# A change to a kernel

A Trainium2 kernel in raw Bass. Each change is traced through the code before it is run; then its result is given, and at the end why.

## The inputs

The reference program's inputs, by name, type and shape:

~~~text
L0_attn_x: float32 [4, 512, 256]
L0_attn_pre_norm_w: float32 [256]
L0_attn_w_a: float32 [256, 256]
L0_attn_w_i: float32 [256, 256]
L0_attn_w_v: float32 [256, 256]
L0_attn_out_proj_w: float32 [256, 256]
L0_attn_decay_bias: float32 [256]
L0_attn_ffn_norm_w: float32 [256]
L0_attn_w_gate_up: float32 [256, 2048]
L0_attn_w_down: float32 [1024, 256]
L0_ffn_w_router: float32 [256, 8]
L0_ffn_w_fc: float32 [8, 256, 256]
L0_ffn_w_proj: float32 [8, 256, 256]
~~~

## The kernel

This version passes the check below. Parts that the changes do not touch are left out, as marked.

~~~python
import concourse.bass as bass
from concourse import mybir
from contextlib import ExitStack
ALU = mybir.AluOpType
ACT = mybir.ActivationFunctionType
F32 = mybir.dt.float32
F32R = mybir.dt.float32r
F16 = mybir.dt.float16
BF16 = mybir.dt.bfloat16
I32 = mybir.dt.int32
U32 = mybir.dt.uint32
AX = mybir.AxisListType
P = 128
# ... lines 14 to 17 left out
GAIN_MIN = 1e-4
LOW = -3.0e38
KB = 1024
class Chain:
    def __init__(self, eng, sem):
        self.eng, self.sem, self.n = eng, sem, 0
    def step(self, ins):
        ins.then_inc(self.sem, 1)
        self.n += 1
        self.eng.wait_ge(self.sem, self.n)
def recurrent_moe_block(nc, x, pre_norm_w, w_a, w_i, w_v, out_proj_w, decay_bias, ffn_norm_w,
                        w_gate_up, w_down, w_router, w_fc, w_proj, out):
    B, S, D = x.shape
    E = w_router.shape[1]
    FF = w_down.shape[0]
    K = D // P
    J = S // P
    T = B * J
# ... lines 36 to 41 left out
    NB = (TOP * T * P - E) // P + E
# ... lines 43 to 49 left out
    with ExitStack() as ctx:
        def sem(name):
            return ctx.enter_context(nc.semaphore(name))
# ... lines 53 to 56 left out
        def room(size):
            at = top[0]
# ... lines 59 to 62 left out
        def put(name, shape, dt=F32, at=None):
            size = SIZE[dt]
            for n in shape[1:]:
                size *= n
            at = room(size) if at is None else at
            return nc.alloc_sbuf_tensor_at(name, shape, dt, offset=ORIGIN + at)
        pre_w, ffn_w, bias = put("pre_w", [P, K]), put("ffn_w", [P, K]), put("bias", [P, K])
        ident, ones = put("ident", [P, P]), put("ones", [P, P])
        before, ones_bf = put("before", [P, P], BF16), put("ones_bf", [P, P], BF16)
# ... lines 72 to 80 left out
        stats, mv = put("stats", [P, T, 6]), put("mv", [P, T, 2])
        tv, rn1, nb1, negm = put("tv", [P, T]), put("rn1", [P, T]), put("nb1", [P, T]), put("negm", [P, T])
# ... lines 83 to 96 left out
        Wpj_hi_at, Wpj_lo_at = room(16 * KB), room(16 * KB)
        Wpj = halves("Wpj", [P, E, K, D], Wpj_hi_at, Wpj_lo_at)
        Waiv_at = Wpj_lo_at
        Waiv = halves("Waiv", [P, K, 3 * D], Waiv_at, Waiv_at + 6 * KB)
        Wo = put("Wo", [P, K, D])
        hT = [(put(f"hT{u}_hi", [P, K, S], F32R, at), put(f"hT{u}_lo", [P, K, S], F32R, at + 4 * KB))
              for u, at in enumerate((Wpj_hi_at, Wpj_hi_at + 8 * KB))]
        slot_at = [room(8 * KB) for _ in range(3)]
        dec = [put(f"dec{b}", [P, K, S], F32, slot_at[b % 3]) for b in range(B)]
        gi = [put(f"gi{b}", [P, K, S], F32, slot_at[b % 3] + 4 * KB) for b in range(B)]
        cum_at = room(4 * KB)
        cum = put("cum", [P, K, S], F32, cum_at)
        X = [put(f"X{b}", [P, J, D]) for b in range(B)]
        h2T_at = [room(8 * KB), slot_at[1]]
        h2T = [(put(f"h2T{u}_hi", [P, K, S], F32R, at), put(f"h2T{u}_lo", [P, K, S], F32R, at + 4 * KB))
# ... lines 112 to 119 stand in the diff
        moe_at = room(20 * KB - 256)
        at_lane = put("at_lane", [P, TOP * T, P], F16, moe_at)
        zero = put("zero", [P, ROW], F32, moe_at)
        id_block = put("id_block", [P, TOP * T, NB + 1], F16, moe_at + 8 * KB)
        h2_first = put("h2_first", [P, J, D], F32, moe_at + 8 * KB + 2560)
        junk_first = put("junk_first", [P, J, D], BF16, moe_at + 8 * KB + 2560)
        over = [moe_at + 12 * KB + 2560]
        def small(name, shape, dt=F32):
# ... lines 128 to 130 left out
            at = over[0]
            over[0] = (at + size + 31) // 32 * 32
            return put(name, shape, dt, at)
# ... lines 134 to 146 left out
        assert over[0] <= moe_at + 20 * KB - 256
        over = [Wpj_lo_at + 12 * KB]
        at_block = small("at_block", [P, TOP * T, NB + 1], F16)
        past, expert_f = small("past", [P, NB + 1, E]), small("expert_f", [P, NB + 1])
        assert over[0] <= Wpj_lo_at + 16 * KB
# ... lines 152 to 156 left out
        yb = [small(f"yb{u}", [P, D]) for u in range(YB)]
        assert over[0] <= moe_at + 20 * KB - 256
        h2 = [h2_first] + [put("h2", [P, J, D], F32, cum_at)] * (B - 1)
        junk = [junk_first] + [put("junk", [P, J, D], BF16, cum_at)] * (B - 1)
        ps = ctx.enter_context(nc.psum_tensor("ps", [P, 8, 512], F32))
# ... lines 162 to 168 stand in the diff
        xT_done, hT_hi, hT_split, xhT_copied = sem("xT_done"), sem("hT_hi"), sem("hT_split"), sem("xhT_copied")
        logit_done, logit_copied = sem("logit_done"), sem("logit_copied")
        q2_ready, q_ready = sem("q2_ready"), sem("q_ready")
        zero_row, zero_stored = sem("zero_row"), sem("zero_stored")
        x_copied = sem("x_copied")
        aiv_done, a_ready, ig_ready, iv_ready = sem("aiv_done"), sem("a_ready"), sem("ig_ready"), sem("iv_ready")
        square_ready, sqrt_ready, signal_ready, rec_ready = (sem("square_ready"), sem("sqrt_ready"),
                                                             sem("signal_ready"), sem("rec_ready"))
        o_done, x1_done, ssq_ready, rn2_ready = sem("o_done"), sem("x1_done"), sem("ssq_ready"), sem("rn2_ready")
        h2_ready, h2T_done, h2T_hi, h2T_split = sem("h2_ready"), sem("h2T_done"), sem("h2T_hi"), sem("h2T_split")
        gap_ready, prob_ready, w_tok_ready, w_tok_stored = (sem("gap_ready"), sem("prob_ready"), sem("w_tok_ready"),
                                                            sem("w_tok_stored"))
        both_ready, count_done, count_taken = sem("both_ready"), sem("count_done"), sem("count_taken")
        block_ready, lane_ready = sem("block_ready"), sem("lane_ready")
        slots_done, routed, experts_ready = sem("slots_done"), sem("routed"), sem("experts_ready")
        g_done, u_done, sg_ready, gu_ready = sem("g_done"), sem("u_done"), sem("sg_ready"), sem("gu_ready")
        gu_hi, gu_split, down_done, down_added = sem("gu_hi"), sem("gu_split"), sem("down_done"), sem("down_added")
        gu_split_pool = sem("gu_split_pool")
        acc_added = [sem(f"acc_added{b}") for b in range(B)]
        xg_loaded = [sem(f"xg_loaded{u}") for u in range(XG)]
        t1_done, xg_hi, xg_split = sem("t1_done"), sem("xg_hi"), sem("xg_split")
        fc_done, relu_done, act_ready = sem("fc_done"), sem("relu_done"), sem("act_ready")
        t2_done, a_hi, a_split = sem("t2_done"), sem("a_hi"), sem("a_split")
        pj_done, p_ready, y_ready = sem("pj_done"), sem("p_ready"), sem("y_ready")
        y_added = [sem(f"y_added{u}") for u in range(2)]
        out_ready, out_stored = sem("out_ready"), sem("out_stored")
        def rows(w):
            return w.rearrange("(k p) n -> p k n", p=P)
        pieces = []
# ... lines 198 to 205 left out
        FFN_FIRST, FFN_ALL = 6, len(pieces)
# ... lines 207 to 210 left out
        ALL = len(pieces)
        UNDER_SCAN, UNDER_ROUTING = ALL - 4, ALL - 1
        w_loaded = [sem(f"w_loaded{n}") for n in range(ALL)]
        TX, LOGIT = 0, 7
        T1, T2, FC, PJ = 2, 3, 6, 7
        DOWN = 4
# ... lines 217 to 220 left out
        FIRST = 4
# ... lines 222 to 233 left out
        def gu_bank(d):
            if d < FIRST:
                return 2 * ((d + 1) % 2)
            return 0 if d <= LAST else 2 * ((d - LAST) % 2)
# ... lines 238 to 288 left out
        def _(pe):
# ... lines 290 to 294 left out
            def transpose_tokens(src, bank, done):
                for k in range(K):
                    for j in range(J):
                        last = nc.tensor.transpose(ps[:, bank + k, j * P:(j + 1) * P],
# ... lines 299 to 305 left out
            def logits(c):
                pe.wait_ge(xhT_copied, c + 1)
                if c == 0:
                    pe.wait_ge(router_loaded, 16)
                for j in range(J):
                    t = J * c + j
                    for k in range(K):
                        last = nc.tensor.matmul(ps[:, LOGIT, t * E:(t + 1) * E], xhT[c % 2][:, k, j * P:(j + 1) * P],
                                                Wr[:, k, :], start=k == 0, stop=k == K - 1)
                last.then_inc(logit_done, 1)
            def aiv(b, n):
                what, r = n // 2, n % 2
                if n == 0:
                    pe.wait_ge(hT_split, K * (b + 1))
                    if b == 0:
                        pe.wait_ge(w_lo, 3)
                p = 6 * b + n - 5
                if p >= 0:
                    pe.wait_ge(*rec_taken(p // 6, p % 6))
                if (b, n) == (B - 1, 1):
                    pe.wait_ge(count_taken, 1)
                col = what * D + r * P
                for m, (l, h) in enumerate(PRODUCTS):
                    for k in range(K):
                        last = product(ps[:, rec_bank(b, n), :], Waiv[l][:, k, col:col + P], hT[b % 2][h][:, k, :],
                                       m + k == 0, m == 2 and k == K - 1)
                last.then_inc(aiv_done, 1)
            def output_projection(b, side):
# ... lines 334 to 340 left out
                for j in (2 * side, 2 * side + 1):
                    for k in range(K):
                        last = nc.tensor.matmul(ps[:, side, (j % 2) * D:(j % 2 + 1) * D],
                                                dec[b][:, k, j * P:(j + 1) * P], Wo[:, k, :], start=k == 0, stop=k == K - 1)
                last.then_inc(o_done, 1)
            def transpose_h2(b, k):
                if k == 0:
                    pe.wait_ge(h2_ready, b + 1)
                    if b == 0:
                        pe.wait_ge(x1_done, J)
                    else:
                        pe.wait_ge(*[(gu_ready, d + 1) for d in TURN if TURN[d] == b][0])
                for j in range(J):
                    last = nc.tensor.transpose(ps[:, k, j * P:(j + 1) * P], h2[b][:, j, k * P:(k + 1) * P], ident[:, :])
                last.then_inc(h2T_done, 1)
            def count():
# ... lines 357 to 360 left out
                nc.tensor.matmul(ps[:, 7, 0:E * T], ones_bf[:, :], bothv, start=True, stop=True).then_inc(count_done, 1)
            def slots():
                pe.wait_ge(a_ready, K * B)
                for k in range(TOP):
                    pe.wait_ge(block_ready, k + 1)
                    pe.wait_ge(lane_ready, 2 * k + 2)
                    for n in range(k * T, (k + 1) * T):
                        last = nc.tensor.matmul(ps[:, 6, 0:NB + 1], at_lane[:, n, :], id_block[:, n, :],
                                                start=n == 0, stop=n == TOP * T - 1)
                last.then_inc(slots_done, 1)
            def gate_up(d, side, part=None):
                b, m = divmod(d, M)
                if side == 0 and part in (None, 0):
                    if m == 0:
                        pe.wait_ge(h2T_split, K * (b + 1))
                    if b == 0 and m in (0, 4):
                        pe.wait_ge(w_lo, FFN_FIRST if m == 0 else FFN_ALL)
                    if d == 0:
                        pe.wait_ge(ig_ready, K * B)
                    if d - 1 in PROJECT:
                        pe.wait_ge(x1_done, J * (PROJECT[d - 1] + 1))
# ... lines 382 to 389 left out
                lo, hi = (0, len(steps)) if part is None else (3 * part, 3 * part + 3)
                for n in range(lo, hi):
                    l, h, k = steps[n]
                    last = product(ps[:, gu_bank(d) + side, :], Wgu[l][:, k, col:col + P], h2T[b % 2][h][:, k, :],
                                   n == 0, n == len(steps) - 1, part is not None)
                if hi == len(steps):
                    last.then_inc(g_done if side == 0 else u_done, 1)
            def down(d, js=range(J)):
                b, m = divmod(d, M)
                if js[0] == 0:
# ... lines 400 to 402 left out
                    if m == 0 and b == 0:
                        pe.wait_ge(iv_ready, K * B)
                for j in js:
                    for n, (l, h) in enumerate(PRODUCTS):
                        last = product(ps[:, DOWN + j // 2, (j % 2) * D:(j % 2 + 1) * D],
                                       guT[d % 2][l][:, j * P:(j + 1) * P], Wd[h][:, m, :],
                                       m == 0 and j % 2 == 0 and n == 0, m == M - 1 and n == 2, True)
                if js[-1] == J - 1:
                    last.then_inc(down_done, 1)
# ... lines 412 to 415 left out
            for n in range(4):
                aiv(0, n)
            transpose_x(1)
            aiv(0, 4)
            aiv(0, 5)
            logits(0)
# ... lines 422 to 453 stand in the diff
            expert = {}
            def load_experts(i):
                n = min(XG, NB - i)
                regs = sets[i // XG % 2][:n]
                pe.reg_load(regs, expert_u[0:1, i:i + n])
                for v, reg in enumerate(regs):
                    expert[i + v] = pe.snap(reg, min_val=0, max_val=E - 1)
            def block_transpose(bank, src, done):
                for k in range(K):
                    last = nc.tensor.transpose(ps[:, bank, k * P:(k + 1) * P], src[:, k * P:(k + 1) * P], ident[:, :])
                last.then_inc(done, 1)
            def layer(bank, lhs, w, v, done):
                for n, (l, h) in enumerate(PRODUCTS):
                    for k in range(K):
                        last = product(ps[:, bank, 0:D], lhs[l][:, k, :], w[h][:, v, k, :],
                                       n + k == 0, n == 2 and k == K - 1)
                last.then_inc(done, 1)
            def expert_in(i):
                if i < NB:
                    pe.wait_ge(xg_loaded[i % XG], 16 * (i // XG + 1))
                    if i:
                        pe.wait_ge(xg_split, i)
                    else:
                        pe.wait_ge(gu_ready, FIRST - 1)
# ... lines 478 to 484 stand in the diff
                    else:
                        pe.wait_ge(count_taken, 1)
                    layer(PJ, aT[i % 2], Wpj, expert[i - 2], pj_done)
            def expert_out(i):
                if 0 <= i - 1 < NB:
                    pe.wait_ge(act_ready, i)
                    if i - 1:
                        pe.wait_ge(a_split, i - 1)
                    block_transpose(T2, act_e[(i - 1) % 2], t2_done)
                if i < NB:
                    pe.wait_ge(xg_split, i + 1)
                    if i:
# ... lines 497 to 503 stand in the diff
                    mine = blocks_of(d)
                    for v, i in enumerate(mine):
                        if i % XG == 0:
                            load_experts(i)
# ... lines 508 to 543 left out
        def _(act):
            A = nc.scalar
            def weights_hi(n):
                if n == UNDER_SCAN:
                    act.wait_ge(aiv_done, 6 * B)
                act.wait_ge(w_loaded[n], 16)
                A.activation(pieces[n][1][0], pieces[n][1][2], ACT.Copy).then_inc(w_hi, 1)
            def normalise_x(c):
                act.wait_ge(rstd_ready, c + 1)
                for j in range(J):
                    t = J * c + j
                    last = A.activation(X[c][:, j, :], X[c][:, j, :], ACT.Identity, scale=rn1[:, t:t + 1],
                                        bias=nb1[:, t:t + 1])
                last.then_inc(xh_ready, 1)
            def store_xh(c):
                act.wait_ge(xh_ready, c + 1)
                act.dma_start(xh_t[c], X[c][:, :, :]).then_inc(xh_stored[c], 16)
            def split_h(c):
                act.wait_ge(xT_done, c + 1)
                if c == 0:
                    act.wait_ge(small_loaded, 48)
                if c >= 2:
                    act.wait_ge(aiv_done, 6 * (c - 1))
                for k in range(K):
                    A.activation(hT[c % 2][0][:, k, :], ps[:, TX + k, :], ACT.Copy,
                                 scale=pre_w[:, k:k + 1]).then_inc(hT_hi, 1)
            def copy_xh(c):
                act.wait_ge(hT_split, K * (c + 1))
                if c >= 2:
                    act.wait_ge(logit_done, c - 1)
                A.activation(xhT[c % 2][:, :, :], ps[:, TX:TX + 2, :], ACT.Copy).then_inc(xhT_copied, 1)
            def decay(b, r):
                act.wait_ge(aiv_done, 6 * b + r + 1)
                if b == 3:
                    act.wait_ge(o_done, 2)
                A.activation(dec[b][:, r, :], ps[:, rec_bank(b, r), :], ACT.Sigmoid, bias=bias[:, r:r + 1]).then_inc(a_ready, 1)
# ... lines 580 to 595 stand in the diff
                    act.wait_ge(x1_done, J * b + j + 1)
                    last = A.activation(junk[b][:, j, :], X[b][:, j, :], ACT.Square, accum_out=ssq[:, J * b + j:J * b + j + 1])
                last.then_inc(ssq_ready, 1)
            def normalise(b):
                act.wait_ge(rn2_ready, b + 1)
                for j in range(J):
                    last = A.activation(h2[b][:, j, :], X[b][:, j, :], ACT.Copy, scale=rn2[:, J * b + j:J * b + j + 1])
                last.then_inc(h2_ready, 1)
            def split_h2(b):
                if b >= 2:
                    act.wait_ge(u_done, M * (b - 1))
                for k in range(K):
                    act.wait_ge(h2T_done, K * b + k + 1)
                    A.activation(h2T[b % 2][0][:, k, :], ps[:, k, :], ACT.Copy,
                                 scale=ffn_w[:, k:k + 1]).then_inc(h2T_hi, 1)
            def probabilities():
                act.wait_ge(gap_ready, 1)
                for k, sign in enumerate((1.0, -1.0)):
                    A.activation(prob[:, k, :], gap[:, :], ACT.Sigmoid, scale=sign).then_inc(prob_ready, 1)
            def gate(d):
                act.wait_ge(g_done, d + 1)
                if d >= 2:
# ... lines 618 to 624 stand in the diff
                    act.wait_ge(down_done, d - 1)
                if d < 2:
                    act.wait_ge(logit_done, B)
                A.activation(guT[d % 2][0][:, :], gu[d % 2][:, :], ACT.Copy).then_inc(gu_hi, 1)
            flat = "p k n -> p (k n)"
            def block_in(i):
                act.wait_ge(t1_done, i + 1)
                if i >= 2:
                    act.wait_ge(fc_done, i - 1)
                A.activation(xgT[i % 2][0][:, :, :].rearrange(flat), ps[:, T1, 0:D], ACT.Copy).then_inc(xg_hi, 1)
            def block_y(i):
# ... lines 636 to 639 left out
                A.activation(yb[i % YB][:, :], ps[:, PJ, 0:D], ACT.Copy,
                             scale=p_slot[:, i % 4:i % 4 + 1]).then_inc(y_ready, 1)
            def block_middle(i):
# ... lines 643 to 645 left out
                A.activation(aT[i % 2][0][:, :, :].rearrange(flat), ps[:, T2, 0:D], ACT.Copy).then_inc(a_hi, 1)
            def block_relu(i):
# ... lines 648 to 650 left out
                A.activation(act_e[i % 2][:, :], ps[:, FC, 0:D], ACT.Relu).then_inc(relu_done, 1)
# ... lines 652 to 655 left out
            for n in range(3):
                weights_hi(n)
            normalise_x(0)
            store_xh(0)
            normalise_x(1)
            split_h(0)
            copy_xh(0)
# ... lines 663 to 675 stand in the diff
            copy_xh(2)
            store_xh(3)
            input_gate(1, 0)
# ... lines 679 to 704 stand in the diff
                gate(d)
                split_gu(d)
                if d < 3:
                    weights_hi(UNDER_SCAN + d)
            weights_hi(ALL - 1)
            for d in range(FIRST, B * M):
                if d <= LAST:
                    for v, i in enumerate(blocks_of(d)):
                        block_in(i)
                        if v == 0 and d > FIRST:
# ... lines 715 to 717 left out
                        if v == 0:
                            gate(d)
# ... lines 720 to 734 left out
                if d in PROJECT or d in TURN:
# ... lines 736 to 740 left out
                    if d in TURN:
                        split_h2(TURN[d])
        @block.vector
        def _(dve):
            chain = Chain(dve, dve_chain)
            V = nc.vector
            def statistics(c):
                dve.wait_ge(x_loaded[c], 16)
                for t in range(J * c, J * (c + 1)):
                    last = V.bn_stats(stats[:, t, :], X[c][:, t % J, :])
                chain.step(last)
                for t in range(J * c, J * (c + 1)):
                    last = V.bn_aggr(mv[:, t, :], stats[:, t, :])
                chain.step(last)
# ... lines 755 to 760 stand in the diff
                    V.scalar_tensor_tensor(out=hT[c % 2][1][:, k, :], in0=ps[:, TX + k, :], scalar=pre_w[:, k:k + 1],
                                           in1=hT[c % 2][0][:, k, :].bitcast(F32), op0=ALU.mult,
                                           op1=ALU.subtract).then_inc(hT_split, 1)
            def scales():
                chain.step(V.tensor_scalar(q2[:, :], mv[:, :, 1], LN_EPS, None, ALU.add))
                chain.step(V.reciprocal(qt[:, :], q2[:, :]))
                chain.step(V.tensor_tensor(qt[:, :], qt[:, :], mv[:, :, 1], ALU.mult))
                V.tensor_scalar(q2[:, :], qt[:, :], RMS_EPS, None, ALU.add).then_inc(q2_ready, 1)
            def gated_value(b, r):
                dve.wait_ge(ig_ready, K * b + r + 1)
                dve.wait_ge(aiv_done, 6 * b + 5 + r)
                V.tensor_tensor(gi[b][:, r, :], gi[b][:, r, :], ps[:, rec_bank(b, 4 + r), :], ALU.mult).then_inc(iv_ready, 1)
# ... lines 773 to 779 stand in the diff
                dve.wait_ge(signal_ready, K * (2 if b == 1 else b) + r + 1)
                if b >= 2:
                    dve.wait_ge(h2T_done, K * b)
                chain.step(V.tensor_scalar(dec[b][:, r, :], dec[b][:, r, :], DECAY_MIN, None, ALU.max))
                chain.step(V.tensor_tensor_scan(cum[:, r, :], restart[:, :], dec[b][:, r, :], 0.0, ALU.max, ALU.mult))
            def recur(b, r):
                chain.step(V.scalar_tensor_tensor(out=gi[b][:, r, :], in0=cum[:, r, :], scalar=1.0, in1=gi[b][:, r, :],
                                                  op0=ALU.min, op1=ALU.mult))
                V.tensor_tensor_scan(dec[b][:, r, :], dec[b][:, r, :], gi[b][:, r, :], 0.0,
                                     ALU.mult, ALU.add).then_inc(rec_ready, 1)
            def add_residual(b, side):
# ... lines 791 to 793 left out
                for j in (2 * side, 2 * side + 1):
                    V.scalar_tensor_tensor(out=X[b][:, j, :], in0=X[b][:, j, :], scalar=q[:, J * b + j:J * b + j + 1],
                                           in1=ps[:, side, (j % 2) * D:(j % 2 + 1) * D],
                                           op0=ALU.mult, op1=ALU.add).then_inc(x1_done, 1)
            def split_h2(b):
                for k in range(K):
                    dve.wait_ge(h2T_hi, K * b + k + 1)
                    V.scalar_tensor_tensor(out=h2T[b % 2][1][:, k, :], in0=ps[:, k, :], scalar=ffn_w[:, k:k + 1],
                                           in1=h2T[b % 2][0][:, k, :].bitcast(F32), op0=ALU.mult,
                                           op1=ALU.subtract).then_inc(h2T_split, 1)
            def take_logits():
                dve.wait_ge(logit_done, B)
                ins = V.tensor_copy(logit[:, :, :], ps[:, LOGIT, 0:T * E].rearrange("p (t e) -> p t e", e=E))
                ins.then_inc(logit_copied, 1)
            def top_two():
                dve.wait_ge(logit_copied, 1)
                te = [P, T, E]
                rank_te = rank8[:, None, :].to_broadcast(te)
                work = logit
                for k in range(TOP):
                    chain.step(V.tensor_reduce(best[:, k, :], work[:, :, :], AX.X, ALU.max))
                    chain.step(V.tensor_tensor(tmp[:, :, :], work[:, :, :], best[:, k, :, None].to_broadcast(te),
                                               ALU.is_equal))
                    chain.step(V.tensor_tensor(tmp[:, :, :], tmp[:, :, :], rank_te, ALU.mult))
                    chain.step(V.tensor_reduce(first[:, k, :], tmp[:, :, :], AX.X, ALU.max))
                    chain.step(V.tensor_tensor(mask[:, k, :, :], rank_te, first[:, k, :, None].to_broadcast(te),
                                               ALU.is_equal))
                    if k == 0:
                        chain.step(V.scalar_tensor_tensor(out=lg2[:, :, :], in0=mask[:, 0, :, :], scalar=LOW,
                                                          in1=logit[:, :, :], op0=ALU.mult, op1=ALU.add))
                        work = lg2
                V.tensor_tensor(both[:, :, :].rearrange("p e t -> p t e"), mask[:, 0, :, :], mask[:, 1, :, :],
                                ALU.add).then_inc(both_ready, 1)
                dve.wait_ge(q_ready, 1)
                chain.step(V.tensor_tensor(gap[:, :], best[:, 0, :], best[:, 1, :], ALU.subtract))
                V.tensor_tensor(gap[:, :], gap[:, :], q[:, :], ALU.mult).then_inc(gap_ready, 1)
# ... lines 830 to 840 left out
            def place_tokens():
# ... lines 842 to 851 left out
                for k in range(TOP):
                    last = V.tensor_tensor(picked[:, k, :, :], mask[:, k, :, :],
# ... lines 854 to 862 left out
            def blocks(k):
                tb = [P, T, NB + 1]
                mine = slice(k * T, (k + 1) * T)
                chain.step(V.tensor_tensor(at_block[:, mine, :], lane16[:, None, 0:NB + 1].to_broadcast(tb),
                                           hi_f[:, mine, None].to_broadcast(tb), ALU.is_equal))
                V.tensor_tensor(id_block[:, mine, :], at_block[:, mine, :],
                                token[:, :, None].to_broadcast(tb), ALU.mult).then_inc(block_ready, 1)
            def lanes(part):
                if part == 0:
                    dve.wait_ge(zero_stored, 48)
                n = TOP * T // 4
                mine = slice(part * n, (part + 1) * n)
                V.tensor_tensor(at_lane[:, mine, :], lane16[:, None, :].to_broadcast([P, n, P]),
                                lo_f[:, mine, None].to_broadcast([P, n, P]), ALU.is_equal).then_inc(lane_ready, 1)
            def experts():
                be = [P, NB + 1, E]
                chain.step(V.tensor_tensor(past[:, :, :], blk_end[:, None, :].to_broadcast(be),
                                           lane[:, 0:NB + 1, None].to_broadcast(be), ALU.is_le))
                chain.step(V.tensor_reduce(expert_f[:, :], past[:, :, :], AX.X, ALU.add))
                V.tensor_scalar(expert_u[:, :], expert_f[:, :], float(E - 1), None, ALU.min)
                V.tensor_scalar(one_of[:, :, 0], past[:, :, 0], -1.0, 1.0, ALU.mult, ALU.add)
                V.tensor_tensor(one_of[:, :, 1:E], past[:, :, 0:E - 1], past[:, :, 1:E],
                                ALU.subtract).then_inc(experts_ready, 1)
            def token_weights():
                dve.wait_ge(prob_ready, TOP)
                for k in range(TOP):
                    last = V.tensor_tensor(prob[:, k, :], prob[:, k, :], q2[:, :], ALU.mult)
                chain.step(last)
                te = [P, T, E]
                V.tensor_tensor(tmp[:, :, :], mask[:, 0, :, :], prob[:, 0, :, None].to_broadcast(te), ALU.mult)
                chain.step(V.tensor_tensor(lg2[:, :, :], mask[:, 1, :, :], prob[:, 1, :, None].to_broadcast(te),
                                           ALU.mult))
                V.tensor_tensor(w_tok[:, :, :], tmp[:, :, :], lg2[:, :, :], ALU.add).then_inc(w_tok_ready, 1)
            def block_list():
                dve.wait_ge(slots_done, 1)
                chain.step(V.tensor_scalar(row_of[:, :], ps[:, 6, 0:NB + 1], 0.0, lane_p[:, 0:1], ALU.is_equal,
# ... lines 899 to 910 stand in the diff
            def split_gu(d):
                dve.wait_ge(gu_hi, d + 1)
                V.tensor_tensor(guT[d % 2][1][:, :], gu[d % 2][:, :], guT[d % 2][0][:, :].bitcast(F32),
                                ALU.subtract).then_inc(gu_split, 1)
            def take_down(b):
                dve.wait_ge(h2_ready, b + 1)
                dve.wait_ge(down_done, M * (b + 1))
                for side in range(2):
                    two = X[b][:, 2 * side:2 * side + 2, :].rearrange("p j d -> p (j d)")
                    last = V.tensor_tensor(two, two, ps[:, DOWN + side, :], ALU.add)
                last.then_inc(down_added, 1)
            def add_down(b):
                dve.wait_ge(acc_added[b], 32)
                dve.wait_ge(down_done, M * (b + 1))
                for side in range(2):
                    two = X[b][:, 2 * side:2 * side + 2, :].rearrange("p j d -> p (j d)")
                    V.tensor_tensor(two, two, ps[:, DOWN + side, :], ALU.add).then_inc(out_ready, 1)
            def block_weight(i):
# ... lines 929 to 933 left out
                V.scalar_tensor_tensor(out=picks[:, i % 2, :], in0=xg[i % XG][:, D:ROW], scalar=1.0,
                                       in1=one_of[:, i, :], op0=ALU.mult, op1=ALU.mult,
                                       accum_out=p_slot[:, i % 4:i % 4 + 1]).then_inc(p_ready, 1)
            flat = "p k n -> p (k n)"
            def block_in(i):
                dve.wait_ge(xg_hi, i + 1)
                V.tensor_tensor(xgT[i % 2][1][:, :, :].rearrange(flat), ps[:, T1, 0:D],
                                xgT[i % 2][0][:, :, :].rearrange(flat).bitcast(F32), ALU.subtract).then_inc(xg_split, 1)
            def block_square(i):
                dve.wait_ge(relu_done, i + 1)
                V.tensor_tensor(act_e[i % 2][:, :], ps[:, FC, 0:D], act_e[i % 2][:, :], ALU.mult).then_inc(act_ready, 1)
            def block_middle(i):
                dve.wait_ge(a_hi, i + 1)
                V.tensor_tensor(aT[i % 2][1][:, :, :].rearrange(flat), ps[:, T2, 0:D],
                                aT[i % 2][0][:, :, :].rearrange(flat).bitcast(F32), ALU.subtract).then_inc(a_split, 1)
            statistics(0)
# ... lines 950 to 1006 stand in the diff
                        block_in(i)
                        if v == 0 and d - 1 in PROJECT:
                            add_residual(PROJECT[d - 1], 1)
                        if v == 0 and d > FIRST:
                            split_gu(d - 1)
                        if v == 1:
                            up(d)
# ... lines 1014 to 1050 left out
        def _(pool):
# ... lines 1052 to 1070 left out
            def root_x(c):
# ... lines 1072 to 1074 left out
                G.tensor_tensor(nb1[:, mine], rn1[:, mine], negm[:, mine], ALU.mult).then_inc(rstd_ready, 1)
# ... lines 1076 to 1078 left out
            def root_h2(b):
                pool.wait_ge(ssq_ready, b + 1)
                mine = slice(J * b, J * (b + 1))
                chain.step(G.tensor_scalar(sn[:, mine], ssq[:, mine], 1.0 / D, RMS_EPS, ALU.mult, ALU.add))
                G.tensor_tensor(rn2[:, mine], sn[:, mine], minus_half[:, mine], ALU.pow).then_inc(rn2_ready, 1)
            def weights_lo(n):
                pool.wait_ge(w_hi, n + 1)
                hi, lo, raw = pieces[n][1]
                G.tensor_tensor(lo, raw, hi.bitcast(F32), ALU.subtract).then_inc(w_lo, 1)
            def split_gu(d):
                pool.wait_ge(gu_hi, d + 1)
                G.tensor_tensor(guT[d % 2][1][:, :], gu[d % 2][:, :], guT[d % 2][0][:, :].bitcast(F32),
                                ALU.subtract).then_inc(gu_split_pool, 1)
# ... lines 1092 to 1105 left out
            def add_sum(u, b):
                pool.dma_start(X[b][:, :, :], acc_t[u][b], accum_op=ALU.add).then_inc(acc_added[b], 16)
            root_x(0)
            for n in range(3):
                weights_lo(n)
# ... lines 1111 to 1125 stand in the diff
            pool.wait_ge(w_tok_stored, 16)
# ... lines 1127 to 1133 stand in the diff
                    if i + XG < NB:
                        gather(i + XG)
                    if i >= 3:
                        scatter(i - 3)
                    if v == 0 and d - 1 in PROJECT:
                        root_h2(PROJECT[d - 1])
# ... lines 1140 to 1149 left out
            pool.wait_ge(h2_ready, B)
# ... lines 1151 to 1179 left out
~~~

## The check

Each version is built for the chip and then run in the instruction-level simulator with its race detector on. The run must end, and the outputs must be finite and agree with the reference within bounds. A version can fail by a data race, a semaphore race, a deadlock, NaN or inf, wrong values, a read of memory that it has not written, or a refusal by the build. The simulator fills memory that was never written with NaN and refuses most reads of bytes that still belong to an earlier tile. The race detector takes semaphore waits and drains, with what follows from them, as order. Queue order serves between TensorE's matmuls and transposes, except in the row-tile case below; on another engine it does not order a compute instruction's write after an earlier compute instruction's read, whatever the distance. It also counts as data races, when nothing orders them, two engines on one PSUM bank and 32-partition quadrant, reads included; two matmuls from different row tiles of one tiling mode into one bank and quadrant; and two Pool instructions in which different Q7 cores both read or both write the same 16 partitions, the cores being counted from each operand's start partition. A wait on an engine's compute instruction covers its earlier compute instructions. Most reads of SBUF or PSUM bytes last written under another tensor's name are refused, padding included.

## Change 1, to the kernel above

~~~diff
--- before.py
+++ after.py
@@ -112,8 +112,8 @@
                for u, at in enumerate(h2T_at)]
         gu_at = room(4 * KB)
         gu = [put(f"gu{u}", [P, S], F32, gu_at + 2 * KB * u) for u in range(2)]
-        gain = [put(f"gain{u}", [P, K, S], F32, at) for u, at in enumerate((cum_at, gu_at))]
         guT_at = room(8 * KB)
+        gain = [put(f"gain{b}", [P, K, S], F32, at) for b, at in enumerate((cum_at, guT_at + 4 * KB, cum_at, gu_at))]
         guT = [(put(f"guT{u}_hi", [P, S], F32R, guT_at + 4 * KB * u),
                 put(f"guT{u}_lo", [P, S], F32R, guT_at + 4 * KB * u + 2 * KB)) for u in range(2)]
         xhT = [put(f"xhT{u}", [P, K, S], F32, guT_at + 4 * KB * u) for u in range(2)]
@@ -162,7 +162,7 @@
         x_loaded = [sem(f"x_loaded{b}") for b in range(B)]
         small_loaded, router_loaded, wo_loaded = sem("small_loaded"), sem("router_loaded"), sem("wo_loaded")
         consts_ready = sem("consts_ready")
-        w_hi, w_lo = sem("w_hi"), sem("w_lo")
+        w_hi, w_lo, we_lo = sem("w_hi"), sem("w_lo"), sem("we_lo")
         dve_chain, pool_chain = sem("dve_chain"), sem("pool_chain")
         var_ready, rstd_ready, xh_ready = sem("var_ready"), sem("rstd_ready"), sem("xh_ready")
         xh_stored = [sem(f"xh_stored{b}") for b in range(B)]
@@ -422,32 +422,32 @@
             aiv(1, 0)
             aiv(1, 1)
             transpose_x(2)
-            for n in range(2, 6):
+            for n in range(2, 4):
                 aiv(1, n)
             logits(1)
+            for n in range(4, 6):
+                aiv(1, n)
             transpose_x(3)
+            logits(2)
             aiv(2, 0)
             aiv(2, 1)
-            logits(2)
-            aiv(2, 2)
-            aiv(2, 3)
             logits(3)
-            aiv(2, 4)
-            aiv(2, 5)
             output_projection(0, 0)
             output_projection(0, 1)
+            for n in range(2, 6):
+                aiv(2, n)
+            transpose_h2(0, 0)
+            transpose_h2(0, 1)
             aiv(3, 0)
             count()
             for n in range(1, 6):
                 aiv(3, n)
-            transpose_h2(0, 0)
-            transpose_h2(0, 1)
             for d in range(FIRST):
                 gate_up(d, 0)
                 gate_up(d, 1)
                 if d:
                     down(d - 1)
-                if d == 2:
+                if d == 0:
                     slots()
             pe.wait_ge(experts_ready, 1)
             sets = [[pe.alloc_register(f"expert{s}_{v}") for v in range(XG)] for s in range(2)]
@@ -478,7 +478,7 @@
                     block_transpose(T1, xg[i % XG], t1_done)
                 if 0 <= i - 2 < NB:
                     if i == 2:
-                        pe.wait_ge(w_lo, ALL)
+                        pe.wait_ge(we_lo, ALL - FFN_ALL)
                     pe.wait_ge(a_split, i - 1)
                     if i - 2:
                         pe.wait_ge(y_ready, i - 2)
@@ -497,7 +497,7 @@
                         pe.wait_ge(act_ready, i)
                     else:
                         pe.wait_ge(routed, 1)
-                        pe.wait_ge(w_lo, FFN_ALL + 4)
+                        pe.wait_ge(we_lo, 4)
                     layer(FC, xgT[i % 2], Wfc, expert[i], fc_done)
             for d in range(FIRST, B * M):
                 if d <= LAST:
@@ -580,16 +580,16 @@
                 act.wait_ge(a_ready, K * b + r + 1)
                 if b == 2:
                     act.wait_ge(rec_ready, r + 1)
-                if b == 3:
-                    act.wait_ge(signal_ready, K + r + 1)
-                A.activation(gain[b % 2][:, r, :], dec[b][:, r, :], ACT.Square).then_inc(square_ready, 1)
+                if b == 1:
+                    act.wait_ge(logit_done, 2)
+                A.activation(gain[b][:, r, :], dec[b][:, r, :], ACT.Square).then_inc(square_ready, 1)
             def input_gate(b, r):
                 act.wait_ge(aiv_done, 6 * b + 3 + r)
                 A.activation(gi[b][:, r, :], ps[:, rec_bank(b, 2 + r), :], ACT.Sigmoid).then_inc(ig_ready, 1)
             def gains(b):
                 for r in range(K):
                     act.wait_ge(square_ready, K * b + r + 1)
-                    A.activation(gain[b % 2][:, r, :], gain[b % 2][:, r, :], ACT.Sqrt, scale=-1.0,
+                    A.activation(gain[b][:, r, :], gain[b][:, r, :], ACT.Sqrt, scale=-1.0,
                                  bias=one[:, 0:1]).then_inc(sqrt_ready, 1)
             def squares(b):
                 for j in range(J):
@@ -618,7 +618,7 @@
                     act.wait_ge(*gu_is_split(d - 2))
                 else:
                     act.wait_ge(signal_ready, K * 3 + d + 1)
-                A.activation(gu[d % 2][:, :], ps[:, gu_bank(d), :], ACT.Sigmoid if d < FIRST else ACT.Silu).then_inc(sg_ready, 1)
+                A.activation(gu[d % 2][:, :], ps[:, gu_bank(d), :], ACT.Silu).then_inc(sg_ready, 1)
             def split_gu(d):
                 act.wait_ge(gu_ready, d + 1)
                 if d >= 2:
@@ -663,13 +663,12 @@
             store_xh(1)
             decay(0, 0)
             decay(0, 1)
-            normalise_x(2)
-            split_h(1)
             input_gate(0, 0)
             input_gate(0, 1)
+            split_h(1)
+            gains(0)
             copy_xh(1)
             store_xh(2)
-            normalise_x(3)
             decay(1, 0)
             decay(1, 1)
             split_h(2)
@@ -679,26 +678,27 @@
             input_gate(1, 1)
             split_h(3)
             copy_xh(3)
-            gains(0)
-            gains(1)
-            for n in range(3, 6):
-                weights_hi(n)
+            weights_hi(3)
+            squares(0)
+            weights_hi(4)
+            weights_hi(5)
+            normalise(0)
             decay(2, 0)
             decay(2, 1)
             input_gate(2, 0)
             input_gate(2, 1)
-            for n in range(6, 9):
-                weights_hi(n)
-            squares(0)
-            normalise(0)
+            weights_hi(6)
+            split_h2(0)
             decay(3, 0)
             decay(3, 1)
             probabilities()
             input_gate(3, 0)
             input_gate(3, 1)
+            gains(1)
             gains(2)
+            weights_hi(7)
+            weights_hi(8)
             gains(3)
-            split_h2(0)
             for n in range(9, 13):
                 weights_hi(n)
             for d in range(FIRST):
@@ -755,6 +755,13 @@
                 V.tensor_scalar(negm[:, J * c:J * (c + 1)], mv[:, J * c:J * (c + 1), 0], -1.0, None, ALU.mult)
                 V.tensor_scalar(tv[:, J * c:J * (c + 1)], mv[:, J * c:J * (c + 1), 1], 1.0 + RMS_EPS,
                                 LN_EPS * RMS_EPS, ALU.mult, ALU.add).then_inc(var_ready, 1)
+            def normalise_x(c):
+                dve.wait_ge(rstd_ready, c + 1)
+                for j in range(J):
+                    t = J * c + j
+                    last = V.tensor_scalar(X[c][:, j, :], X[c][:, j, :], mv[:, t, 0:1], rn1[:, t:t + 1],
+                                           ALU.subtract, ALU.mult)
+                last.then_inc(xh_ready, 1)
             def split_h(c):
                 for k in range(K):
                     dve.wait_ge(hT_hi, K * c + k + 1)
@@ -773,7 +780,7 @@
             def signal(b, r):
                 dve.wait_ge(sqrt_ready, K * b + r + 1)
                 dve.wait_ge(iv_ready, K * b + r + 1)
-                V.scalar_tensor_tensor(out=gi[b][:, r, :], in0=gain[b % 2][:, r, :], scalar=GAIN_MIN, in1=gi[b][:, r, :],
+                V.scalar_tensor_tensor(out=gi[b][:, r, :], in0=gain[b][:, r, :], scalar=GAIN_MIN, in1=gi[b][:, r, :],
                                        op0=ALU.max, op1=ALU.mult).then_inc(signal_ready, 1)
             def cumulate(b, r):
                 dve.wait_ge(square_ready, K * b + r + 1)
@@ -899,12 +906,12 @@
                                            ALU.mult))
                 V.scalar_tensor_tensor(out=gather_u[:, :], in0=ps[:, 6, 0:NB + 1], scalar=float(N), in1=row_of[:, :],
                                        op0=ALU.add, op1=ALU.add).then_inc(routed, 1)
-            def gate(d):
+            def weights_lo(n):
+                dve.wait_ge(w_hi, n + 1)
+                hi, lo, raw = pieces[n][1]
+                V.tensor_tensor(lo, raw, hi.bitcast(F32), ALU.subtract).then_inc(we_lo, 1)
+            def up(d):
                 dve.wait_ge(sg_ready, d + 1)
-                chain.step(V.tensor_tensor(gu[d % 2][:, :], gu[d % 2][:, :], ps[:, gu_bank(d), :], ALU.mult))
-            def up(d):
-                if d >= FIRST:
-                    dve.wait_ge(sg_ready, d + 1)
                 dve.wait_ge(u_done, d + 1)
                 V.tensor_tensor(gu[d % 2][:, :], gu[d % 2][:, :], ps[:, gu_bank(d) + 1, :],
                                 ALU.mult).then_inc(gu_ready, 1)
@@ -950,57 +957,63 @@
             statistics(1)
             split_h(0)
             statistics(2)
+            normalise_x(2)
             dve.wait_ge(consts_ready, 1)
             V.tensor_copy(lane16[:, :], lane_i[:, :])
             V.tensor_copy(token[:, :], token_i[:, :])
             chain.step(V.tensor_copy(lane[:, :], lane_i[:, :]))
             V.tensor_scalar(lane_p[:, :], token[:, 0:1], float(N), None, ALU.add)
             chain.step(V.tensor_scalar(rank8[:, :], lane[:, 0:E], -1.0, float(E), ALU.mult, ALU.add))
+            statistics(3)
             split_h(1)
-            statistics(3)
-            scales()
             gated_value(0, 0)
             gated_value(0, 1)
-            split_h(2)
-            gated_value(1, 0)
-            gated_value(1, 1)
-            split_h(3)
+            normalise_x(3)
+            scales()
             signal(0, 0)
             signal(0, 1)
             cumulate(0, 0)
             recur(0, 0)
+            split_h(2)
             cumulate(0, 1)
             recur(0, 1)
-            take_logits()
-            signal(1, 0)
-            signal(1, 1)
-            top_two()
+            split_h(3)
+            gated_value(1, 0)
+            gated_value(1, 1)
             add_residual(0, 0)
             add_residual(0, 1)
+            take_logits()
+            top_two()
             gated_value(2, 0)
             gated_value(2, 1)
             take_counts()
             place_tokens()
-            token_weights()
+            split_h2(0)
             blocks(0)
+            blocks(1)
             gated_value(3, 0)
             gated_value(3, 1)
-            blocks(1)
-            split_h2(0)
+            token_weights()
+            lanes(0)
+            lanes(1)
+            lanes(2)
+            lanes(3)
+            experts()
+            signal(1, 0)
+            signal(1, 1)
             signal(2, 0)
             signal(2, 1)
             signal(3, 0)
             signal(3, 1)
             for d in range(FIRST):
-                gate(d)
                 up(d)
-                if d < 2:
-                    lanes(2 * d)
-                    lanes(2 * d + 1)
-                if d == 1:
-                    experts()
-                if d == 2:
+                if d == 0:
                     block_list()
+                if d < 3:
+                    weights_lo(FFN_ALL + 2 * d)
+                    weights_lo(FFN_ALL + 2 * d + 1)
+            weights_lo(ALL - 2)
+            weights_lo(ALL - 1)
             for d in range(FIRST, B * M):
                 if d <= LAST:
                     for v, i in enumerate(blocks_of(d)):
@@ -1111,15 +1124,11 @@
             for c in range(1, B):
                 root_x(c)
             root_q()
+            root_h2(0)
             for n in range(3, 9):
-                weights_lo(n)
-            root_h2(0)
-            for n in range(9, 13):
                 weights_lo(n)
             for d in range(FIRST):
                 split_gu(d)
-                if d < 3:
-                    weights_lo(UNDER_SCAN + d)
             pool.wait_ge(routed, 1)
             for c in range(B):
                 pool.wait_ge(xh_stored[c], 16)
@@ -1127,7 +1136,6 @@
             pool.wait_ge(zero_stored, 48)
             for i in range(XG):
                 gather(i)
-            weights_lo(ALL - 1)
             pool.wait_ge(x_copied, 16)
             for d in range(FIRST, LAST + 1):
                 for v, i in enumerate(blocks_of(d)):
~~~

### Trace

1. Diff in order.
- `gain` becomes four names: gain0 and gain2 at `cum_at`, gain1 at `guT_at + 4 * KB`, gain3 at `gu_at`.
- New semaphore `we_lo`, with waits on it in `expert_in` and `expert_out`.
- PE order: `logits(2)`, `output_projection(0, *)`, `transpose_h2(0, *)` and `slots()` move earlier, and `aiv(1, 4..5)` and `aiv(2, 2..5)` later.
- ACT `decay`: the b==3 wait on `signal_ready` is removed, and b==1 waits `logit_done` 2. `gains` indexes `gain[b]`.
- ACT `gate` always uses `Silu`. The ACT sequence is reordered: `normalise_x(2)` and `(3)` go to DVE, `gains(0)` moves earlier, `gains(1)` later.
- DVE gains `normalise_x` and `weights_lo`, loses `gate`, and is reordered.
- Pool loses `weights_lo` for n of 9 and above.

2. Sizes. `copy_xh` copies `ps[:, TX:TX + 2, :]` into `xhT[c % 2][:, :, :]`, so K=2 and S=512. D is 256, J is 4, and four gains give B=4. A `[P, K, S]` F32 tensor takes 2*512*4 = 4096 bytes per partition. gain1 therefore covers `guT_at`+4096 to +8192. `xhT[u]` lies at `guT_at + 4 * KB * u`, so xhT1 covers exactly the same bytes. guT1_hi and guT1_lo cover them too.

3. Who uses xhT1? `copy_xh(1)` and `copy_xh(3)` write it, and `logits(1)` and `logits(3)` read it. The new `act.wait_ge(logit_done, 2)` in `decay(1, r)` covers `logits(0)` and `logits(1)`, so the Square into gain1 comes after the read by `logits(1)`. The other pair remains to be placed.

4. ACT order after the change:
- `gains(0)`, `copy_xh(1)`, `store_xh(2)`, `decay(1, 0)`, `decay(1, 1)`;
- `split_h(2)`, `copy_xh(2)`, `store_xh(3)`, `input_gate(1, 0)`, `input_gate(1, 1)`;
- `split_h(3)`, `copy_xh(3)`, then much later `gains(1)`, after `input_gate(3, 1)`.

The Squares of `decay(1, 0)` and `decay(1, 1)` fill gain1, both r planes. Then `copy_xh(3)` writes `xhT[3 % 2]`, which is xhT1, over all 4096 bytes. Finally `gains(1)` issues `A.activation(gain[b][:, r, :], gain[b][:, r, :], ACT.Sqrt, ...)`, which reads gain1. Its last writer under the name gain1 was the Square, but the bytes were last written under xhT1. No printed line writes gain1 again between, and `square_ready` tells nothing about the overwrite.

5. Could the consumption come before `copy_xh(3)`? The only reader of the squares is `gains(1)`, and the ACT queue places it behind `copy_xh(3)`. The Trainium skill's PSUM page states that the ScalarE queue is strict FIFO, so no schedule reverses the two. The collision is certain. Without a name check, the values would be sqrt(1 - x) of normalised tokens, which is wrong as well.

6. Would the race detector object to these same bytes first?
- Square then `copy_xh(3)`: `copy_xh(3)` waits `hT_split` 8. DVE gives that after `hT_hi` 8, which ACT `split_h(3)` raises after the Squares. That is ordered.
- `logits(3)` reading xhT1 against the Sqrt write: ACT `decay(3)` waits `o_done` 2, and PE issues `output_projection` after `logits(3)`. That is ordered too.
- `copy_xh(3)` then the Sqrt: `xhT_copied` 4 is awaited by `logits(3)`, and the same `o_done` wait closes it.

So the fault is a refused read, not a race.

7. Does execution reach `gains(1)` without a hang? `decay(1)` needs `logits(1)`, which PE issues after `aiv(1, 3)`. There p = 6+3-5 = 4, the slot of `gated_value(0, 0)`, which DVE issues before `split_h(2)`. `logits(1)` needs `copy_xh(1)`, which precedes `decay(1)` on ACT. `gains(0)` needs only `square_ready` 1 and 2. `output_projection(0)` needs the recurrence of block 0, and DVE issues `recur(0, 1)` before `split_h(3)`. `squares(0)` needs `x1_done` 4, raised by `add_residual(0, *)` with no dependence on ACT work that comes later. `normalise(0)` needs Pool `root_h2(0)`, which now precedes `weights_lo(3)`. `split_h2(0)` needs `transpose_h2(0, *)`, issued after `aiv(2, 5)` and before `aiv(3, 0)`; `decay(3)` comes after it. `probabilities` needs only `top_two` and `q_ready`. No cycle appears. `rec_taken` and `rec_bank` are left out, so those banks are not judged.

8. `xh_ready` is now raised by ACT for c=0 and 1 and by DVE for c=2 and 3. Could DVE's increment meet a wait meant for `normalise_x(1)`? DVE runs `split_h(0)` first, which waits `hT_hi` 2 from ACT `split_h(0)`, issued after `normalise_x(1)`. The third increment is ordered behind the second, so this closes. The scalars of `V.tensor_scalar` are two `[P, 1]` F32 operands, `mv` and `rn1`; the DVE page asks for one shared dtype, which holds.

9. gain0 and gain2 at `cum_at`: `decay(2, r)` waits `rec_ready` r+1, after `recur(0, r)` has read `cum`. gain3 at `gu_at` now has no other gain before it, so the removed `signal_ready` wait guarded only the former gain1. `gate(d)` for d<2 waits `signal_ready` 7 or 8, after the reads of gain3[r]. These close.

10. Counts of weight pieces. The old Pool did 3 + 6 + 4 + 3 + 1 = 17, so ALL is 17. Pool keeps 9, and `FFN_ALL` would be 9. DVE does 9 to 14 in the loop, then 15 and 16, eight in all, matching `ALL - FFN_ALL`. `weights_lo(13)` at d=2 needs `w_hi` 14, which ACT raises after `split_gu(0)`. No cycle.

11. `slots()` at d==0 writes bank 6. `gate_up(0)` uses banks 2 and 3, and `down` uses 4 and 5, so those are apart. DVE writes `lanes` and `blocks` before `up(0)`, so `slots()` can finish and `block_list` follows.

12. Weighing. On every schedule, `copy_xh(3)` overwrites gain1 before `gains(1)` reads it, and semaphores order all three accesses. The forecast is that the simulator will refuse the Sqrt's read of gain1, whose bytes belong to xhT1. Wrong values would follow only if that read were let through. A race in an unseen bank assignment is a lesser possibility.

Verdict before the run: it reads memory that it has not written, or goes out of bounds (chance of passing: 3 in 100).

### Result

The version read memory that it had not written, or went out of bounds.

~~~text
RuntimeError: Attempt to read data for sbuf tensor gain1_128 (id: 86) accessed memory that's potentially conflicting with
  - xhT1_136 (line 68, 
~~~

## Trying a fix

Steps 4 and 5 already found this: `gain1_128` is read by `gains(1)` after `xhT1_136` was written over it by `copy_xh(3)`. The message is cut after `line 68`. Block 3 needs another buffer: `xhT0`, guarded until `logits(2)` has read it.

~~~diff
--- before.py
+++ after.py
@@ -311,5 +311,5 @@
                     t = J * c + j
                     for k in range(K):
-                        last = nc.tensor.matmul(ps[:, LOGIT, t * E:(t + 1) * E], xhT[c % 2][:, k, j * P:(j + 1) * P],
+                        last = nc.tensor.matmul(ps[:, LOGIT, t * E:(t + 1) * E], xhT[int(c == 1)][:, k, j * P:(j + 1) * P],
                                                 Wr[:, k, :], start=k == 0, stop=k == K - 1)
                 last.then_inc(logit_done, 1)
@@ -571,6 +571,6 @@
                 act.wait_ge(hT_split, K * (c + 1))
                 if c >= 2:
-                    act.wait_ge(logit_done, c - 1)
-                A.activation(xhT[c % 2][:, :, :], ps[:, TX:TX + 2, :], ACT.Copy).then_inc(xhT_copied, 1)
+                    act.wait_ge(logit_done, 2 * c - 3)
+                A.activation(xhT[int(c == 1)][:, :, :], ps[:, TX:TX + 2, :], ACT.Copy).then_inc(xhT_copied, 1)
             def decay(b, r):
                 act.wait_ge(aiv_done, 6 * b + r + 1)
~~~

Only block 1 now uses `xhT1`, so the squares survive until `gains(1)` and `signal(1, r)`. `copy_xh(2)` still waits for count 1 and `copy_xh(3)` for count 3. PE issues `logits(2)` without needing `copy_xh(3)`, so no cycle arises. `split_gu(0)` waits `logit_done` B before reusing `xhT0`, and `split_gu(1)` follows the `gain1` reads through `gu_ready`. No space is added. A second fault behind left-out waits or banks remains the main risk. Chance of passing: 80 in 100.

The patched version passed the check.

The run confirms that block 3's copy in `xhT0` removes the refusal, and the check met no second fault behind it; the patched version was not run on a chip. The patch cures the fault: the squares stay intact until the Sqrt. The two hunks were tested together. It gives up an overlap: the last copy now waits for `logits(2)` instead of `logits(1)`. Another place to mend is the offset of `gain1`.

## Why change 1 failed

The rule is the stated check: most reads of bytes last written under another tensor's name are refused, the Sqrt's read of `gain1` among them. The added `act.wait_ge(logit_done, 2)` guards the earlier contents of the shared bytes, not the later overwrite.

The ScalarE queue is strict FIFO by the skill's PSUM page, and the waits that step 6 names put the end of `copy_xh(3)` before the Sqrt, so a chip would be harmed: the Sqrt would take normalised tokens instead of squares, and `signal(1, r)` would use the result.

The starting kernel kept its odd gain at `gu_at`, clear of those bytes.

The trace in hindsight. The forecast was right. Steps 4 and 5 decided it, and step 6 holds in placing the refusal ahead of a race. Step 7 rests partly on left-out lines: the slot returned by `rec_taken`, and the waits at the head of `output_projection` and `add_residual`. The first result settles that the run reaches the refused read. The patched version passed, so the later places in steps 10 and 11, where DVE's `weights_lo` and `block_list` come after that read, ran without a fault as well.

To carry over. When a scratch buffer is moved over a buffer that is reused in rotation, list every later write of that rotation up to the scratch's last read; a wait for the earlier contents' reader does not cover the next write.
